# A change to a kernel

A Trainium2 kernel in raw Bass. Each change is traced through the code before it is run; then its result is given, and at the end why.

## The inputs

The reference program's inputs, by name, type and shape:

~~~text
L0_attn_data: float32 [8, 256, 512]
L0_attn_mask: int32 [512, 512]
L0_attn_weight: float32 [512, 512]
L0_attn_bias: float32 [512]
L0_ffn_router_weight: float32 [64, 512]
L0_ffn_router_bias: float32 [64]
L0_ffn_expert_bias: float32 [64, 512]
L1_attn_Wq: float32 [4096, 512]
L1_attn_Wk_down: float32 [256, 512]
L1_attn_Wv_down: float32 [256, 512]
L1_attn_Wk_up: float32 [1024, 256]
L1_attn_Wv_up: float32 [1024, 256]
L1_attn_Wo: float32 [512, 4096]
L1_ffn_gate_w: float32 [1376, 512]
L1_ffn_up_w: float32 [1376, 512]
L1_ffn_down_w: float32 [512, 1376]
L1_ffn_gate_scale: float32 []
L1_ffn_up_scale: float32 []
L1_ffn_down_scale: float32 []
~~~

## The kernel

This version passes the check below. Parts that the changes do not touch are left out, as marked.

~~~python
from contextlib import ExitStack
import concourse.bass as bass
from concourse import mybir
F32 = mybir.dt.float32
F32R = mybir.dt.float32r
I32 = mybir.dt.int32
ALU = mybir.AluOpType
ACT = mybir.ActivationFunctionType
AX_X = mybir.AxisListType.X
P = 128
HID = 512
KC = HID // P
BATCH, SEQ = 8, 256
TOKENS = BATCH * SEQ
TILES = TOKENS // P
EXPERTS = 64
BLOCK = 32
EPS = 1e-5
KV_HEADS = 8
GROUP = 4
HEAD = 128
LATENT = 32
PAIRS = BATCH // 2
PAIR = 2 * SEQ
KV_DOWN, KV_UP = KC * 2 * KV_HEADS * LATENT, 2 * KV_HEADS * HEAD
KV_PIECE = (KV_DOWN + 2 * KV_UP) // TILES
SCALE = float(HEAD) ** -0.5
MASKED = -1.0e30
INTER = 1376
CHUNKS = -(-INTER // P)
GROUPS = TILES // 4
HI, LO = 0, 1
PASSES = ((HI, HI), (LO, HI), (HI, LO))
# ... lines 34 to 36 left out
    first = depth + depth % 2 + 2
# ... lines 38 to 51 left out
        self.half = half
# ... lines 53 to 80 left out
def wait_alone(eng, done, value, ready):
    if not known(value):
        eng.lower_val(value)
    eng.wait_ge(ready, 1)
    eng.wait_ge(done, value)
def tile_of(x, t):
    return x[:, bass.ds(t, 1), :].rearrange("p a f -> p (a f)")
def hi_part(act, parts, src):
    return act.activation(parts[HI], src, ACT.Copy)
def lo_part(dve, parts, src):
    return dve.tensor_tensor(parts[LO], src, parts[HI].bitcast(F32), ALU.subtract)
def build(nc, x_in, mask_t, w0_t, bias0, router_t, router_bias, expert_bias, kv_weights,
          wq_g, wo_g, gate_c, up_c, down_c, scales, out):
    whole = ExitStack()
    def sem(name):
        return whole.enter_context(nc.semaphore(name))
    def sb(name, shape, dt=F32, stack=whole):
        return stack.enter_context(nc.sbuf_tensor(name, shape, dt))
    def ps(name, shape, stack):
        return stack.enter_context(nc.psum_tensor(name, shape, F32))
    def split(name, shape, stack=whole):
        return [sb(name + "_hi", shape, F32R, stack), sb(name + "_lo", shape, F32R, stack)]
    k_scr = nc.dram_tensor("k_scratch", [KV_HEADS, 2, P, TOKENS], F32, kind="Internal").ap()
    v_scr = nc.dram_tensor("v_scratch", [KV_HEADS, PAIRS, 2, P, 4, HEAD], F32, kind="Internal").ap()
# ... lines 105 to 107 left out
        half = sb("half", [P, 1])
# ... lines 109 to 145 left out
        y_done, xb_done, x_done = sem("a_y_done"), sem("a_xb_done"), sem("a_x_done")
# ... lines 147 to 150 left out
            def _(sp):
                def load(t, par):
                    if not known(t) or t >= 2:
                        sp.wait_ge(x_loaded[par], 8 * (t - par))
                    sp.dma_start(x[:, bass.ds(t, 1), :], x_in[bass.ds(t * P, P), :].rearrange("(a p) f -> p a f", a=1)).then_inc(x_loaded[par], 16)
                def load_kv(t, par):
                    if not known(t) or t >= 2:
                        sp.wait_ge(kv_lo, t - 1)
                    sp.dma_start(kv_raw[:, bass.ds(par, 1), :], kv_weights[bass.ds(t, 1), :, :].rearrange("a p n -> p a n")).then_inc(kv_loaded[par], 16)
                def body(i, par, live):
                    if live(0):
                        load(i, par)
                    if live(4):
                        load_kv(i - 4, par)
                skewed(sp, 4, body)
            @block.scalar
            def _(act):
                act.dma_start(mask[:, :, :], mask_t.rearrange("(c p) n -> p c n", p=P)).then_inc(mask_loaded, 16)
                act.dma_start(w_raw[:, :, :], w0_t.rearrange("(c p) n -> p c n", p=P)).then_inc(w_loaded, 16)
                act.dma_start(bias[:, :], bias0.partition_broadcast(P)).then_inc(bias_loaded, 16)
                load_next(act)
                act.wait_ge(masked, 1)
                hi_part(act, [w[:, :, :] for w in w0], w_raw[:, :, :]).then_inc(w_hi_done, 1)
                def body(i, par, live):
                    if live(2):
                        t, pt = i - 2, par
                        act.wait_ge(t_done, t + 1)
                        if not known(t) or t >= 2:
                            act.wait_ge(y_done, t - 1)
                        hi_part(act, [p[:, :, :] for p in ht[pt]], ps_t[:, pt, :].rearrange("p (c n) -> p c n", c=KC)).then_inc(hi_done, 1)
                    if live(1):
                        t, pt = i - 1, (par - 1) % 2
                        if not known(t) or t >= 2:
                            act.wait_ge(t_done, t - 1)
                        ln.activate(act, h[:, pt, :], tile_of(x, t), t).then_inc(h_done, 1)
                    if live(3):
                        t, pt = i - 3, (par - 3) % 2
                        act.wait_ge(kv_loaded[pt], 8 * (t - pt) + 16)
                        hi_part(act, [tile_of(w, t) for w in kv_w], kv_raw[:, pt, :]).then_inc(kv_hi, 1)
                skewed(act, 3, body)
            @block.gpsimd
            def _(pool):
                pool.memset(half[:, :], -0.5).then_inc(zeroed, 1)
                pool.memset(ident[:, :], 0.0).then_inc(zeroed, 1)
                pool.wait_ge(zeroed, 2)
                pool.affine_select(out=ident[:, :], in_=ident[:, :], compare_op=ALU.not_equal, fill=1.0, base=0,
                                   pattern=[[-1, P]], channel_multiplier=1).then_inc(consts, 1)
                pool.wait_ge(consts, 1)
                pool.wait_ge(bias_loaded, 16)
                def body(i, par, live):
                    if live(2):
                        t = i - 2
                        pool.wait_ge(h_done, t + 1)
                        pool.tensor_tensor(tile_of(x, t), tile_of(x, t), bias[:, :], ALU.add).then_inc(xb_done, 1)
                    if live(0):
                        ln.power(pool, i)
                skewed(pool, 2, body)
# ... lines 208 to 308 left out
        top_done, rest_done, inv_done, chosen_done = sem("b_top_done"), sem("b_rest_done"), sem("b_inv_done"), sem("b_chosen_done")
# ... lines 310 to 313 left out
            def _(pool):
                pool.memset(one_zero[:, 0:1], 1.0).then_inc(zeroed, 1)
                pool.wait_ge(zeroed, 1)
                pool.memset(one_zero[:, 1:2], 0.0).then_inc(zeroed, 1)
                pool.wait_ge(zeroed, 2)
                pool.memset(weights.expert_bias[EXPERTS:P, :], 0.0).then_inc(zeroed, 1)
                pool.wait_ge(zeroed, 3)
                pool.memset(chosen[:, :, EXPERTS:P], 0.0).then_inc(zeroed, 1)
                def body(i, par, live):
                    if live(0):
                        ln.power(pool, i)
                skewed(pool, 0, body)
# ... lines 326 to 444 left out
def normalize_for_attention(nc, sem, sb, ps, x, ident, ln, h3):
    with ExitStack() as st:
# ... lines 447 to 451 left out
        with nc.Block() as block:
            @block.gpsimd
            def _(pool):
                def body(i, par, live):
                    if live(0):
                        ln.power(pool, i)
                skewed(pool, 0, body)
            @block.scalar
            def _(act):
                def body(i, par, live):
                    if live(1):
                        t, pt = i - 1, (par - 1) % 2
                        if not known(t) or t >= 2:
                            act.wait_ge(t_done, t - 1)
                        ln.activate(act, h[:, pt, :], tile_of(x, t), t).then_inc(h_done, 1)
                    if live(2):
                        t, pt = i - 2, par
                        act.wait_ge(t_done, t + 1)
                        hi_part(act, [p[:, :, bass.ds(t * P, P)] for p in h3], transposed(pt)).then_inc(hi_done, 1)
                skewed(act, 2, body)
            @block.vector
            def _(dve):
                def body(i, par, live):
                    if live(0):
                        ln.stats(dve, x[:, bass.ds(i, 1), :], i, par)
                    if live(3):
                        t, pt = i - 3, (par - 3) % 2
                        dve.wait_ge(hi_done, t + 1)
                        lo_part(dve, [p[:, :, bass.ds(t * P, P)] for p in h3], transposed(pt)).then_inc(lo_done, 1)
                    if live(0):
                        ln.aggregate(dve, i, par)
                        ln.variance(dve, i, par)
                skewed(dve, 3, body)
            @block.tensor
            def _(pe):
                def body(i, par, live):
                    if live(2):
                        t, pt = i - 2, par
                        pe.wait_ge(h_done, t + 1)
                        if not known(t) or t >= 2:
                            pe.wait_ge(lo_done, t - 1)
                        for c in range(KC):
                            last = pe.transpose(ps_t[:, pt, c * P:(c + 1) * P], h[:, pt, c * P:(c + 1) * P], ident[:, :])
                        last.then_inc(t_done, 1)
                skewed(pe, 2, body)
# ... lines 497 to 505 left out
def keys_and_values(nc, sem, sb, ps, split, ident, h3, kv_w, k_scr, v_scr):
    SPAN = 4 * SEQ
    BANKS, STAGES = 8, 4
    tasks = kv_tasks()
    at = {task: n for n, task in enumerate(tasks)}
# ... lines 511 to 516 left out
    with ExitStack() as st:
# ... lines 518 to 523 left out
        bank = ps("kv_banks", [P, BANKS, HID], st)
# ... lines 525 to 540 left out
        with nc.Block() as block:
            @block.sync
            def _(sp):
                for k, n in enumerate(stage_order):
                    kind, quad, a, b = tasks[n]
                    sp.wait_ge(lo_done, lo_count[n])
                    if k >= STAGES:
                        sp.wait_ge(stored[k % STAGES], 32 * (k // STAGES))
                    for part in (HI, LO):
                        src = stage[k % STAGES][part][:, :].bitcast(F32)
                        if kind == "K":
                            pair = 2 * quad + a
                            sp.dma_start(k_scr[b, part, :, pair * PAIR:(pair + 1) * PAIR], src).then_inc(stored[k % STAGES], 16)
                        else:
                            pair = 2 * quad + a // 4
                            sp.dma_start(v_scr[4 * b:4 * b + 4, pair, part, :, a % 4, :].rearrange("g p d -> p g d"),
                                         src.rearrange("p (g d) -> p g d", g=4)).then_inc(stored[k % STAGES], 16)
                for k in range(STAGES):
                    sp.wait_ge(stored[k], 32 * (len(stage_order) // STAGES))
            @block.scalar
            def _(act):
                for n, (kind, quad, a, b) in enumerate(tasks):
                    act.wait_ge(task_done, n + 1)
                    if kind == "Z":
                        before = [at[("C", q, jp, 1)] for q, jp in [(quad, a // 2 - 2) if a >= 4 else (quad - 1, a // 2 + 2)] if q >= 0]
                        if before:
                            act.wait_ge(task_done, before[0] + 1)
                        act.activation(z[:, a // 2 % 2, :, a % 2, :].rearrange("p h (t l) -> p h t l", t=2),
                                       bank[:, n % BANKS, :].rearrange("p (t h l) -> p h t l", t=2, h=KV_HEADS), ACT.Copy).then_inc(z_done, 1)
                    else:
                        if kind == "C" and quad == 1:
                            act.wait_ge(task_done, at[("K", 0, 1, KV_HEADS - 1) if a < 2 else ("V", 0, 7, 1)] + 1)
                        k = stage_count.get(n, 0)
                        if k >= STAGES:
                            act.wait_ge(stored[k % STAGES], 32 * (k // STAGES))
                        parts, src = outlet(n)
                        hi_part(act, parts, src).then_inc(hi_done, 1)
            @block.vector
            def _(dve):
                for k, n in enumerate(hi_order):
                    dve.wait_ge(hi_done, k + 1)
                    parts, src = outlet(n)
                    lo_part(dve, parts, src).then_inc(lo_done, 1)
            @block.tensor
            def _(pe):
                for n, (kind, quad, a, b) in enumerate(tasks):
                    freed(pe, n)
                    out = bank[:, n % BANKS, :]
                    if kind == "Z":
                        for c in range(KC):
                            for m, (u, v) in enumerate(PASSES):
                                tokens = h3[u][:, c, quad * SPAN:(quad + 1) * SPAN].rearrange("p (n j) -> p n j", j=8)[:, :, a]
                                last = pe.matmul(out, tokens, down_w[v][:, c, :], start=(c == 0 and m == 0), stop=(c == KC - 1 and m == 2))
                    elif kind == "C":
                        pe.wait_ge(z_done, down_count[at[("Z", quad, 2 * a + 1, 0)]])
                        for h in range(4):
                            last = pe.transpose(out[:, h * P:(h + 1) * P], z[:, a % 2, 4 * b + h, :, :].rearrange("p j l -> p (j l)"), ident[:, :])
                    elif kind == "K":
                        if (a, b) == (0, 0):
                            pe.wait_ge(lo_done, lo_count[at[("C", quad, 1, 1)]])
                        for c in range(2):
                            for m, (u, v) in enumerate(PASSES):
                                last = pe.matmul(out, up_w[0][u][:, c, b * HEAD:(b + 1) * HEAD],
                                                 latent[v][:, c, 2 * a:2 * a + 2, :, :].rearrange("p b h m -> p (b h m)"),
                                                 start=(c == 0 and m == 0), stop=(c == 1 and m == 2))
                    else:
                        if (a, b) == (0, 0):
                            pe.wait_ge(lo_done, lo_count[at[("C", quad, 3, 1)]])
                        for c in range(2):
                            for m, (u, v) in enumerate(PASSES):
                                rows = latent[u][:, 2 + c, a // 2, 4 * (a % 2):4 * (a % 2) + 4, :].rearrange("p h m -> p (h m)")
                                last = pe.matmul(out, rows, up_w[1][v][:, c, b * HID:(b + 1) * HID],
                                                 start=(c == 0 and m == 0), stop=(c == 1 and m == 2))
                    last.then_inc(task_done, 1)
def attention(nc, sem, sb, ps, split, x, ident, h3, wq_g, wo_g, k_scr, v_scr):
    HEADS = 2 * GROUP
    with ExitStack() as st:
        wq = split("wq", [P, KC, GROUP * HEAD], st)
        wo = split("wo", [P, GROUP, HID], st)
        raw = sb("w_raw", [P, 4, HID], F32, st)
        q = split("q", [P, GROUP, PAIR], st)
        k = split("k", [P, PAIR], st)
        v = split("v", [P, 4, HEAD], st)
        prob = sb("prob", [P, 2, GROUP, 3 * P], F32, st)
        neg_max = sb("neg_max", [P, 2, GROUP, 2], F32, st)
        row_sum = sb("row_sum", [P, 2, GROUP, 2], F32, st)
        inv_sum = sb("inv_sum", [P, 2, GROUP, 2], F32, st)
        prob_t = split("prob_t", [P, 3, GROUP * P], st)
        o = [split(f"o{n}", [P, 2, GROUP, P], st) for n in range(2)]
        causal = sb("causal", [P, 2 * P], F32, st)
        ps_s = ps("ps_s", [P, 2, HID], st)
        ps_q = ps("ps_q", [P, 2, HID], st)
        ps_t = ps("ps_t", [P, 2, HID], st)
        ps_o = ps("ps_o", [P, 2, HID], st)
        k_loaded, v_loaded, raw_loaded = sem("k_loaded"), sem("v_loaded"), sem("raw_loaded")
        mask_zero, mask_done = sem("mask_zero"), sem("mask_done")
        w_hi, w_lo = sem("w_hi"), sem("w_lo")
        s_done = sem("s_done")
        scored = sem("scored")
        exped, inv_done, normed = sem("exped"), sem("inv_done"), sem("normed")
        q_done, q_hi, q_read = sem("q_done"), sem("q_hi"), sem("q_read")
        t_done, t_hi, t_lo = sem("pt_done"), sem("pt_hi"), sem("pt_lo")
        pv_done, o_hi, o_lo = sem("pv_done"), sem("o_hi"), sem("o_lo")
        y_done, y_read = sem("y_done"), sem("y_read")
        UNITS = PAIRS * KV_HEADS
        LAST = KV_HEADS - 1
        def groups(eng, group):
            group(0, True, False)
            with eng.Fori(1, LAST) as g:
                group(g, False, False)
            group(LAST, False, True)
        with nc.Block() as block:
            @block.sync
            def _(sp):
                def load_raw(src, sets):
                    if not known(sets) or sets >= 1:
                        sp.wait_ge(w_lo, 4 * sets)
                    sp.dma_start(raw[:, :, :], src).then_inc(raw_loaded, 16)
                def group(g, first, last):
                    for p in range(PAIRS):
                        u = PAIRS * g + p
                        if not (first and p == 0):
                            sp.wait_ge(s_done, HEADS * u)
                        for part in (HI, LO):
                            sp.dma_start(k[part][:, :].bitcast(F32), k_scr[bass.ds(g, 1), part, :, p * PAIR:(p + 1) * PAIR].rearrange("a p n -> p (a n)")).then_inc(k_loaded, 16)
                        if not (first and p == 0):
                            sp.wait_ge(pv_done, 4 * u)
                        for part in (HI, LO):
                            sp.dma_start(v[part][:, :, :].bitcast(F32), v_scr[bass.ds(g, 1), p, part, :, :, :].rearrange("a p t d -> p (a t) d")).then_inc(v_loaded, 16)
                        if p == 0:
                            load_raw(wo_g[bass.ds(g, 1), :, :, :].rearrange("a p h n -> p (a h) n"), 2 * g + 1)
                        if p == 1 and not last:
                            load_raw(wq_g[bass.ds(g + 1, 1), :, :, :].rearrange("a p c n -> p (a c) n"), 2 * g + 2)
                load_raw(wq_g[0, :, :, :], 0)
                groups(sp, group)
            @block.gpsimd
            def _(pool):
                pool.memset(causal[:, :], 0.0).then_inc(mask_zero, 1)
                pool.wait_ge(mask_zero, 1)
                pool.affine_select(out=causal[:, P:2 * P], in_=causal[:, P:2 * P], compare_op=ALU.is_ge, fill=MASKED, base=0,
                                   pattern=[[-1, P]], channel_multiplier=1).then_inc(mask_done, 1)
                def group(g, first, last):
                    for p in range(PAIRS):
                        for b in range(2):
                            for h in range(GROUP):
                                wait_alone(pool, inv_done, HEADS * (PAIRS * g + p) + GROUP * b + h + 1, mask_done)
                                pool.tensor_scalar(prob[:, b, h, 0:P], prob[:, b, h, 0:P], inv_sum[:, b, h, 0:1], 1.0, ALU.mult, ALU.mult)
                                pool.tensor_scalar(prob[:, b, h, P:3 * P], prob[:, b, h, P:3 * P], inv_sum[:, b, h, 1:2], 1.0,
                                                   ALU.mult, ALU.mult).then_inc(normed, 1)
                groups(pool, group)
            @block.scalar
            def _(act):
                def query_hi(h, count):
                    act.wait_ge(q_done, count)
                    hi_part(act, [w[:, h, :] for w in q], ps_q[:, h % 2, :]).then_inc(q_hi, 1)
                def weight_hi(w, n, sets):
                    if n == 0:
                        act.wait_ge(raw_loaded, 16 * sets + 16)
                    hi_part(act, [part[:, n, :] for part in w], raw[:, n, :]).then_inc(w_hi, 1)
                def group(g, first, last):
                    for p in range(PAIRS):
                        u = PAIRS * g + p
                        start = first and p == 0
                        more = not (last and p == PAIRS - 1)
                        for b in range(2):
                            for h in range(GROUP):
                                act.wait_ge(scored, HEADS * u + GROUP * b + h + 1)
                                act.activation(prob[:, b, h, 0:P], prob[:, b, h, 0:P], ACT.Exp, scale=-1.0,
                                               bias=neg_max[:, b, h, 0:1], accum_out=row_sum[:, b, h, 0:1])
                                act.activation(prob[:, b, h, P:3 * P], prob[:, b, h, P:3 * P], ACT.Exp, scale=-1.0,
                                               bias=neg_max[:, b, h, 1:2], accum_out=row_sum[:, b, h, 1:2]).then_inc(exped, 1)
                        def query(h):
                            if more:
                                query_hi(h, GROUP * (u + 1) + h + 1)
                            if p == 0:
                                if h == 0 and not first:
                                    act.wait_ge(y_done, 4 * u)
                                weight_hi(wo, h, 2 * g + 1)
                        def prob_hi(b, blk):
                            act.wait_ge(t_done, 6 * u + 3 * b + blk + 1)
                            if not (start and b == 0):
                                act.wait_ge(pv_done, 4 * u + 2 * b - 1 + (blk > 0))
                            hi_part(act, [w[:, blk, :] for w in prob_t], ps_t[:, (b + blk) % 2, :]).then_inc(t_hi, 1)
                        def out_hi(b, half):
                            act.wait_ge(pv_done, 4 * u + 2 * b + half + 1)
                            if not start:
                                act.wait_ge(y_done, 4 * (u - 1) + 2 * b + half + 1)
                            hi_part(act, [w[:, half, :, :].rearrange("p h n -> p (h n)") for w in o[b]], ps_o[:, half, :]).then_inc(o_hi, 1)
                        query(0)
                        prob_hi(0, 0)
                        prob_hi(0, 1)
                        query(1)
                        prob_hi(0, 2)
                        out_hi(0, 0)
                        out_hi(0, 1)
                        query(2)
                        prob_hi(1, 0)
                        prob_hi(1, 1)
                        query(3)
                        prob_hi(1, 2)
                        out_hi(1, 0)
                        out_hi(1, 1)
                        if p == 2 and not last:
                            act.wait_ge(q_done, GROUP * (u + 2))
                            for n in range(4):
                                weight_hi(wq, n, 2 * g + 2)
                for n in range(4):
                    weight_hi(wq, n, 0)
                for h in range(GROUP):
                    query_hi(h, h + 1)
                groups(act, group)
            @block.vector
            def _(dve):
                def query_lo(h, count):
                    dve.wait_ge(q_hi, count)
                    lo_part(dve, [w[:, h, :] for w in q], ps_q[:, h % 2, :]).then_inc(q_read, 1)
                def weight_lo(w, n, sets):
                    dve.wait_ge(w_hi, 4 * sets + n + 1)
                    lo_part(dve, [part[:, n, :] for part in w], raw[:, n, :]).then_inc(w_lo, 1)
                def group(g, first, last):
                    for p in range(PAIRS):
                        u = PAIRS * g + p
                        start = first and p == 0
                        more = not (last and p == PAIRS - 1)
                        def score(b, h):
                            if not start and h == 0:
                                dve.wait_ge(t_done, 6 * (u - 1) + 3 * b + 3)
                            wait_alone(dve, s_done, HEADS * u + GROUP * b + h + 1, mask_done)
                            dve.tensor_tensor_reduce(out=prob[:, b, h, 0:P], in0=ps_s[:, h % 2, 0:P], in1=causal[:, P:2 * P], scale=-SCALE,
                                                     scalar=3.0e38, op0=ALU.add, op1=ALU.min, accum_out=neg_max[:, b, h, 0:1])
                            dve.tensor_tensor_reduce(out=prob[:, b, h, P:3 * P], in0=ps_s[:, h % 2, 2 * P:4 * P], in1=causal[:, :], scale=-SCALE,
                                                     scalar=3.0e38, op0=ALU.add, op1=ALU.min, accum_out=neg_max[:, b, h, 1:2]).then_inc(scored, 1)
                        def inverse(b, h):
                            dve.wait_ge(exped, HEADS * u + GROUP * b + h + 1)
                            dve.reciprocal(inv_sum[:, b, h, :], row_sum[:, b, h, :]).then_inc(inv_done, 1)
                        def query(h):
                            if more:
                                query_lo(h, GROUP * (u + 1) + h + 1)
                            if p == 0:
                                weight_lo(wo, h, 2 * g + 1)
                        def prob_lo(b, blk):
                            dve.wait_ge(t_hi, 6 * u + 3 * b + blk + 1)
                            lo_part(dve, [w[:, blk, :] for w in prob_t], ps_t[:, (b + blk) % 2, :]).then_inc(t_lo, 1)
                        def out_lo(b, half):
                            dve.wait_ge(o_hi, 4 * u + 2 * b + half + 1)
                            lo_part(dve, [w[:, half, :, :].rearrange("p h n -> p (h n)") for w in o[b]], ps_o[:, half, :]).then_inc(o_lo, 1)
                        def add(b, half):
                            dve.wait_ge(y_done, 4 * u + 2 * b + half + 1)
                            t = 4 * p + 2 * b + half
                            dve.tensor_tensor(x[:, t, :], ps_q[:, half, :], x[:, t, :], ALU.add).then_inc(y_read, 1)
                        for h in range(3):
                            score(0, h)
                        inverse(0, 0)
                        score(0, 3)
                        inverse(0, 1)
                        score(1, 0)
                        inverse(0, 2)
                        score(1, 1)
                        score(1, 2)
                        inverse(0, 3)
                        score(1, 3)
                        for h in range(GROUP):
                            inverse(1, h)
                        query(0)
                        prob_lo(0, 0)
                        prob_lo(0, 1)
                        query(1)
                        prob_lo(0, 2)
                        out_lo(0, 0)
                        out_lo(0, 1)
                        query(2)
                        prob_lo(1, 0)
                        prob_lo(1, 1)
                        query(3)
                        prob_lo(1, 2)
                        out_lo(1, 0)
                        out_lo(1, 1)
                        split_next = p == 2 and not last
                        for n in range(4):
                            add(n // 2, n % 2)
                            if split_next and n < 2:
                                weight_lo(wq, 2 * n, 2 * g + 2)
                                weight_lo(wq, 2 * n + 1, 2 * g + 2)
                for n in range(4):
                    weight_lo(wq, n, 0)
                for h in range(GROUP):
                    query_lo(h, h + 1)
                groups(dve, group)
            @block.tensor
            def _(pe):
                def project_query(h, pair):
                    for c in range(KC):
                        for n, (a, b) in enumerate(PASSES):
                            last = pe.matmul(ps_q[:, h % 2, :], wq[a][:, c, h * HEAD:(h + 1) * HEAD], h3[b][:, c, pair * PAIR:(pair + 1) * PAIR],
                                             start=(c == 0 and n == 0), stop=(c == KC - 1 and n == 2))
                    last.then_inc(q_done, 1)
                def group(g, first, last):
                    for p in range(PAIRS):
                        u = PAIRS * g + p
                        start = first and p == 0
                        more = not (last and p == PAIRS - 1)
                        def scores(b):
                            for h in range(GROUP):
                                n = HEADS * u + GROUP * b + h
                                if not start or b or h >= 2:
                                    pe.wait_ge(scored, n - 1)
                                for half in range(2):
                                    at = (2 * b + half) * P
                                    for m, (i, j) in enumerate(PASSES):
                                        done = pe.matmul(ps_s[:, h % 2, 2 * P * half:2 * P * (half + 1)], q[i][:, h, at:at + P],
                                                         k[j][:, b * SEQ:(b + 1) * SEQ], start=(m == 0), stop=(m == 2))
                                done.then_inc(s_done, 1)
                        def query(h):
                            if not more:
                                return
                            if h == 0 and p == PAIRS - 1:
                                pe.wait_ge(w_lo, 4 * (2 * g + 2) + 4)
                            if h < 2:
                                if not start:
                                    pe.wait_ge(y_read, 4 * u - 1 + h)
                            else:
                                pe.wait_ge(q_read, GROUP * (u + 1) + h - 1)
                            project_query(h, (p + 1) % PAIRS)
                        def flip(b, blk):
                            n = 6 * u + 3 * b + blk
                            if blk == 0:
                                pe.wait_ge(normed, HEADS * u + GROUP * (b + 1))
                            if not start or b or blk == 2:
                                pe.wait_ge(t_lo, n - 1)
                            for h in range(GROUP):
                                done = pe.transpose(ps_t[:, (b + blk) % 2, h * P:(h + 1) * P], prob[:, b, h, blk * P:(blk + 1) * P], ident[:, :])
                            done.then_inc(t_done, 1)
                        def values(b):
                            if b == 0:
                                pe.wait_ge(v_loaded, 32 * u + 32)
                            for half, blocks in enumerate((((0, 0),), ((1, 0), (2, 1)))):
                                if not (start and b == 0):
                                    pe.wait_ge(o_lo, 4 * u + 2 * b - 1 + half)
                                for n, (blk, tile) in enumerate(blocks):
                                    pe.wait_ge(t_lo, 6 * u + 3 * b + blk + 1)
                                    for m, (i, j) in enumerate(PASSES):
                                        done = pe.matmul(ps_o[:, half, :], v[i][:, 2 * b + tile, :], prob_t[j][:, blk, :],
                                                         start=(n == 0 and m == 0), stop=(n == len(blocks) - 1 and m == 2))
                                done.then_inc(pv_done, 1)
                        def output(b, half):
                            if b == 0 and half == 0 and p == 0:
                                pe.wait_ge(w_lo, 4 * (2 * g + 1) + 4)
                            if b == 0:
                                if more:
                                    pe.wait_ge(q_read, GROUP * (u + 1) + 3 + half)
                                else:
                                    pe.wait_ge(y_read, 4 * u - 1 + half)
                            else:
                                pe.wait_ge(y_read, 4 * u + 1 + half)
                            pe.wait_ge(o_lo, 4 * u + 2 * b + half + 1)
                            for h in range(GROUP):
                                for m, (i, j) in enumerate(PASSES):
                                    done = pe.matmul(ps_q[:, half, :], o[b][i][:, half, h, :], wo[j][:, h, :],
                                                     start=(h == 0 and m == 0), stop=(h == GROUP - 1 and m == 2))
                            done.then_inc(y_done, 1)
                        pe.wait_ge(k_loaded, 32 * u + 32)
                        pe.wait_ge(q_read, GROUP * (u + 1))
                        scores(0)
                        scores(1)
                        query(0)
                        flip(0, 0)
                        flip(0, 1)
                        query(1)
                        flip(0, 2)
                        values(0)
                        query(2)
                        flip(1, 0)
                        flip(1, 1)
                        query(3)
                        flip(1, 2)
                        values(1)
                        for n in range(4):
                            output(n // 2, n % 2)
                pe.wait_ge(w_lo, 4)
                for h in range(GROUP):
                    if h >= 2:
                        pe.wait_ge(q_read, h - 1)
                    project_query(h, 0)
                groups(pe, group)
def feed_forward(nc, sem, sb, ps, split, x, ident, ln, gate_c, up_c, down_c, scales, out):
    with ExitStack() as st:
        gate = split("gate", [P, CHUNKS, KC, P], st)
        up = split("up", [P, CHUNKS, KC, P], st)
        down = split("down", [P, CHUNKS, HID], st)
        raw = [sb(f"f_raw{n}", [P, HID], F32, st) for n in range(3)]
        h = sb("h3n", [P, 4, HID], F32, st)
# ... lines 932 to 943 left out
        down_used, y_done, x_done, stored = sem("f_down_used"), sem("f_y_done"), sem("f_x_done"), sem("f_stored")
        LAST = GROUPS - 1
        weights = (gate, up, down)
        FLIP = 2 * CHUNKS
        def groups(eng, group):
            group(0, True, False)
            with eng.Fori(1, LAST) as g:
                group(g, False, False)
            group(LAST, False, True)
# ... lines 953 to 956 left out
        with nc.Block() as block:
            @block.sync
            def _(sp):
                sp.dma_start(scale[:, :], scales.partition_broadcast(P)).then_inc(scale_loaded, 16)
                for c in range(CHUNKS):
                    for n, src in enumerate((gate_c, up_c, down_c)):
                        if c:
                            sp.wait_ge(w_lo, 3 * (c - 1) + n + 1)
                        sp.dma_start(raw[n][:, :], src[c, :, :]).then_inc(raw_loaded[n], 16)
                def group(g, first, last):
                    for tt in range(4):
                        t = 4 * g + tt
                        sp.wait_ge(x_done, t + 1)
                        sp.dma_start(out[bass.ds(t * P, P), :].rearrange("(a p) f -> p a f", a=1), x[:, bass.ds(t, 1), :]).then_inc(stored, 16)
                groups(sp, group)
                sp.wait_ge(stored, 16 * TILES)
            @block.gpsimd
            def _(pool):
                def group(g, first, last):
                    for tt in range(4):
                        ln.power(pool, 4 * g + tt)
                groups(pool, group)
            @block.scalar
            def _(act):
                def flipped(g):
                    for tt in range(4):
                        act.wait_ge(t_done, 4 * g + tt + 1)
                        ring = tt if known(g) and g == 0 else (FLIP + tt) % 4
                        hi_part(act, [w[:, :, tt * P:(tt + 1) * P] for w in ht], ps_r[:, ring, :].rearrange("p (c n) -> p c n", c=KC)).then_inc(h_hi, 1)
                def weight_hi(c):
                    for n, w in enumerate(weights):
                        act.wait_ge(raw_loaded[n], 16 * (c + 1))
                        hi_part(act, piece(w, c), raw[n][:, :]).then_inc(w_hi, 1)
                def group(g, first, last):
                    for c in range(CHUNKS):
                        at = CHUNKS * g + c
                        if first and c + 1 < CHUNKS:
                            weight_hi(c + 1)
                        act.wait_ge(gate_done, at + 1)
                        if not (first and c == 0):
                            act.wait_ge(inner_lo, at)
                        act.activation(act_buf[:, :], ps_r[:, 2 * c % 4, :], ACT.Silu, scale=scale[:, 0:1]).then_inc(silu_done, 1)
                        act.wait_ge(prod_done, at + 1)
                        if c >= 2:
                            act.wait_ge(down_used, (CHUNKS - 1) * g + c - 1)
                        elif not first:
                            act.wait_ge(y_done, 4 * g)
                        hi_part(act, [w[:, :] for w in inner[c % 2]], act_buf[:, :]).then_inc(inner_hi, 1)
                    if not last:
                        flipped(g + 1)
                act.wait_ge(scale_loaded, 16)
                weight_hi(0)
                flipped(0)
                groups(act, group)
            @block.vector
            def _(dve):
# ... lines 1013 to 1022 left out
                def flipped(g):
                    for tt in range(4):
                        dve.wait_ge(h_hi, 4 * g + tt + 1)
                        ring = tt if known(g) and g == 0 else (FLIP + tt) % 4
                        lo_part(dve, [w[:, :, tt * P:(tt + 1) * P] for w in ht], ps_r[:, ring, :].rearrange("p (c n) -> p c n", c=KC)).then_inc(h_lo, 1)
                def weight_lo(c):
                    for n, w in enumerate(weights):
                        dve.wait_ge(w_hi, 3 * c + n + 1)
                        lo_part(dve, piece(w, c), raw[n][:, :]).then_inc(w_lo, 1)
                def group(g, first, last):
                    for c in range(CHUNKS):
                        at = CHUNKS * g + c
                        if first and c + 1 < CHUNKS:
                            weight_lo(c + 1)
                        if not last and 2 <= c < 6:
                            normalize(g + 1, c - 2)
                        dve.wait_ge(up_done, at + 1)
                        dve.wait_ge(silu_done, at + 1)
                        dve.scalar_tensor_tensor(act_buf[:, :], ps_r[:, (2 * c + 1) % 4, :], scale[:, 1:2], act_buf[:, :],
                                                 ALU.mult, ALU.mult).then_inc(prod_done, 1)
                        dve.wait_ge(inner_hi, at + 1)
                        lo_part(dve, [w[:, :] for w in inner[c % 2]], act_buf[:, :]).then_inc(inner_lo, 1)
                    if not last:
                        flipped(g + 1)
                    for tt in range(4):
                        t = 4 * g + tt
                        dve.wait_ge(y_done, t + 1)
                        tile = x[:, bass.ds(t, 1), :].rearrange("p a f -> p (a f)")
                        dve.scalar_tensor_tensor(tile, ps_y[:, tt, :], scale[:, 2:3], tile, ALU.mult, ALU.add).then_inc(x_done, 1)
                dve.wait_ge(scale_loaded, 16)
                for tt in range(4):
# ... lines 1054 to 1058 left out
            def _(pe):
                def flip(g):
                    for tt in range(4):
                        pe.wait_ge(h_done, 4 * g + tt + 1)
                        ring = tt if known(g) and g == 0 else (FLIP + tt) % 4
                        if not known(g) or g >= 1:
                            pe.wait_ge((silu_done, prod_done)[tt % 2], CHUNKS * g - (1 if tt < 2 else 0))
                        for c in range(KC):
                            last = pe.transpose(ps_r[:, ring, c * P:(c + 1) * P], h[:, tt, c * P:(c + 1) * P], ident[:, :])
                        last.then_inc(t_done, 1)
                def project(w, c, bank, done):
                    for k in range(KC):
                        for n, (a, b) in enumerate(PASSES):
                            last = pe.matmul(ps_r[:, bank, :], w[a][:, c, k, :], ht[b][:, k, :], start=(k == 0 and n == 0), stop=(k == KC - 1 and n == 2))
                    last.then_inc(done, 1)
                def multiply_down(g, c, first):
                    pe.wait_ge(inner_lo, CHUNKS * g + c + 1)
# ... lines 1076 to 1133 left out
def kernel(**inputs):
# ... lines 1135 to 1138 left out
    args = [nc.dram_tensor(name, a.shape, mybir.dt.from_np(a.dtype), kind="ExternalInput").ap() for name, a in arrays.items()]
    out = nc.dram_tensor("out", (TOKENS, HID), F32, kind="ExternalOutput").ap()
# ... lines 1141 to 1144 left out
~~~

## The check

Each version is built for the chip and then run in the instruction-level simulator with its race detector on. The run must end, and the outputs must be finite and agree with the reference within bounds. A version can fail by a data race, a semaphore race, a deadlock, NaN or inf, wrong values, a read of memory that it has not written, or a refusal by the build. The simulator fills memory that was never written with NaN and refuses most reads of bytes that still belong to an earlier tile.

## Change 1, to the kernel above

~~~diff
--- before.py
+++ after.py
@@ -618,8 +618,10 @@
         wq = split("wq", [P, KC, GROUP * HEAD], st)
         wo = split("wo", [P, GROUP, HID], st)
         raw = sb("w_raw", [P, 4, HID], F32, st)
-        q = split("q", [P, GROUP, PAIR], st)
-        k = split("k", [P, PAIR], st)
+        q_first = sb("q_first", [P, GROUP, 2, P], F32, st)
+        q_second = split("q_second", [P, GROUP, 2, P], st)
+        k = split("k", [P, 2, SEQ], st)
+        k_first = sb("k_first", [P, 2, P], F32, st)
         v = split("v", [P, 4, HEAD], st)
         prob = sb("prob", [P, 2, GROUP, 3 * P], F32, st)
         neg_max = sb("neg_max", [P, 2, GROUP, 2], F32, st)
@@ -634,6 +636,7 @@
         ps_o = ps("ps_o", [P, 2, HID], st)
         k_loaded, v_loaded, raw_loaded = sem("k_loaded"), sem("v_loaded"), sem("raw_loaded")
         mask_zero, mask_done = sem("mask_zero"), sem("mask_done")
+        k_joined = sem("k_joined")
         w_hi, w_lo = sem("w_hi"), sem("w_lo")
         s_done = sem("s_done")
         scored = sem("scored")
@@ -662,7 +665,7 @@
                         if not (first and p == 0):
                             sp.wait_ge(s_done, HEADS * u)
                         for part in (HI, LO):
-                            sp.dma_start(k[part][:, :].bitcast(F32), k_scr[bass.ds(g, 1), part, :, p * PAIR:(p + 1) * PAIR].rearrange("a p n -> p (a n)")).then_inc(k_loaded, 16)
+                            sp.dma_start(k[part][:, :, :].rearrange("p b n -> p (b n)").bitcast(F32), k_scr[bass.ds(g, 1), part, :, p * PAIR:(p + 1) * PAIR].rearrange("a p n -> p (a n)")).then_inc(k_loaded, 16)
                         if not (first and p == 0):
                             sp.wait_ge(pv_done, 4 * u)
                         for part in (HI, LO):
@@ -681,9 +684,15 @@
                                    pattern=[[-1, P]], channel_multiplier=1).then_inc(mask_done, 1)
                 def group(g, first, last):
                     for p in range(PAIRS):
+                        u = PAIRS * g + p
+                        pool.wait_ge(k_loaded, 32 * u + 32)
+                        if not (first and p == 0):
+                            pool.wait_ge(s_done, HEADS * u)
+                        parts = [w[:, :, 0:P].bitcast(F32) for w in k]
+                        pool.tensor_tensor(k_first[:, :, :], parts[HI], parts[LO], ALU.add).then_inc(k_joined, 1)
                         for b in range(2):
                             for h in range(GROUP):
-                                wait_alone(pool, inv_done, HEADS * (PAIRS * g + p) + GROUP * b + h + 1, mask_done)
+                                wait_alone(pool, inv_done, HEADS * u + GROUP * b + h + 1, mask_done)
                                 pool.tensor_scalar(prob[:, b, h, 0:P], prob[:, b, h, 0:P], inv_sum[:, b, h, 0:1], 1.0, ALU.mult, ALU.mult)
                                 pool.tensor_scalar(prob[:, b, h, P:3 * P], prob[:, b, h, P:3 * P], inv_sum[:, b, h, 1:2], 1.0,
                                                    ALU.mult, ALU.mult).then_inc(normed, 1)
@@ -692,7 +701,9 @@
             def _(act):
                 def query_hi(h, count):
                     act.wait_ge(q_done, count)
-                    hi_part(act, [w[:, h, :] for w in q], ps_q[:, h % 2, :]).then_inc(q_hi, 1)
+                    by_tile = ps_q[:, h % 2, :].rearrange("p (b t n) -> p b t n", b=2, t=2)
+                    act.activation(q_first[:, h, :, :], by_tile[:, :, 0, :], ACT.Copy)
+                    hi_part(act, [w[:, h, :, :] for w in q_second], by_tile[:, :, 1, :]).then_inc(q_hi, 1)
                 def weight_hi(w, n, sets):
                     if n == 0:
                         act.wait_ge(raw_loaded, 16 * sets + 16)
@@ -731,19 +742,19 @@
                         prob_hi(0, 1)
                         query(1)
                         prob_hi(0, 2)
+                        query(2)
                         out_hi(0, 0)
                         out_hi(0, 1)
-                        query(2)
                         prob_hi(1, 0)
                         prob_hi(1, 1)
                         query(3)
                         prob_hi(1, 2)
-                        out_hi(1, 0)
-                        out_hi(1, 1)
                         if p == 2 and not last:
                             act.wait_ge(q_done, GROUP * (u + 2))
                             for n in range(4):
                                 weight_hi(wq, n, 2 * g + 2)
+                        out_hi(1, 0)
+                        out_hi(1, 1)
                 for n in range(4):
                     weight_hi(wq, n, 0)
                 for h in range(GROUP):
@@ -753,7 +764,12 @@
             def _(dve):
                 def query_lo(h, count):
                     dve.wait_ge(q_hi, count)
-                    lo_part(dve, [w[:, h, :] for w in q], ps_q[:, h % 2, :]).then_inc(q_read, 1)
+                    by_tile = ps_q[:, h % 2, :].rearrange("p (b t n) -> p b t n", b=2, t=2)
+                    lo_part(dve, [w[:, h, :, :] for w in q_second], by_tile[:, :, 1, :]).then_inc(q_read, 1)
+                def add(u, p, b, half):
+                    dve.wait_ge(y_done, 4 * u + 2 * b + half + 1)
+                    t = 4 * p + 2 * b + half
+                    dve.tensor_tensor(x[:, t, :], ps_q[:, half, :], x[:, t, :], ALU.add).then_inc(y_read, 1)
                 def weight_lo(w, n, sets):
                     dve.wait_ge(w_hi, 4 * sets + n + 1)
                     lo_part(dve, [part[:, n, :] for part in w], raw[:, n, :]).then_inc(w_lo, 1)
@@ -784,48 +800,47 @@
                         def out_lo(b, half):
                             dve.wait_ge(o_hi, 4 * u + 2 * b + half + 1)
                             lo_part(dve, [w[:, half, :, :].rearrange("p h n -> p (h n)") for w in o[b]], ps_o[:, half, :]).then_inc(o_lo, 1)
-                        def add(b, half):
-                            dve.wait_ge(y_done, 4 * u + 2 * b + half + 1)
-                            t = 4 * p + 2 * b + half
-                            dve.tensor_tensor(x[:, t, :], ps_q[:, half, :], x[:, t, :], ALU.add).then_inc(y_read, 1)
-                        for h in range(3):
+                        for h in range(GROUP):
                             score(0, h)
-                        inverse(0, 0)
-                        score(0, 3)
-                        inverse(0, 1)
-                        score(1, 0)
-                        inverse(0, 2)
-                        score(1, 1)
-                        score(1, 2)
-                        inverse(0, 3)
-                        score(1, 3)
+                        if not start:
+                            add(u - 1, (p - 1) % PAIRS, 1, 1)
+                        for h in range(GROUP):
+                            inverse(0, h)
+                        for h in range(GROUP):
+                            score(1, h)
+                        query(0)
                         for h in range(GROUP):
                             inverse(1, h)
-                        query(0)
                         prob_lo(0, 0)
                         prob_lo(0, 1)
                         query(1)
                         prob_lo(0, 2)
+                        query(2)
                         out_lo(0, 0)
                         out_lo(0, 1)
-                        query(2)
                         prob_lo(1, 0)
                         prob_lo(1, 1)
                         query(3)
                         prob_lo(1, 2)
+                        split_next = p == 2 and not last
+                        if split_next:
+                            weight_lo(wq, 0, 2 * g + 2)
+                            weight_lo(wq, 1, 2 * g + 2)
+                        add(u, p, 0, 0)
                         out_lo(1, 0)
+                        if split_next:
+                            weight_lo(wq, 2, 2 * g + 2)
                         out_lo(1, 1)
-                        split_next = p == 2 and not last
-                        for n in range(4):
-                            add(n // 2, n % 2)
-                            if split_next and n < 2:
-                                weight_lo(wq, 2 * n, 2 * g + 2)
-                                weight_lo(wq, 2 * n + 1, 2 * g + 2)
+                        if split_next:
+                            weight_lo(wq, 3, 2 * g + 2)
+                        add(u, p, 0, 1)
+                        add(u, p, 1, 0)
                 for n in range(4):
                     weight_lo(wq, n, 0)
                 for h in range(GROUP):
                     query_lo(h, h + 1)
                 groups(dve, group)
+                add(UNITS - 1, PAIRS - 1, 1, 1)
             @block.tensor
             def _(pe):
                 def project_query(h, pair):
@@ -844,11 +859,9 @@
                                 n = HEADS * u + GROUP * b + h
                                 if not start or b or h >= 2:
                                     pe.wait_ge(scored, n - 1)
-                                for half in range(2):
-                                    at = (2 * b + half) * P
-                                    for m, (i, j) in enumerate(PASSES):
-                                        done = pe.matmul(ps_s[:, h % 2, 2 * P * half:2 * P * (half + 1)], q[i][:, h, at:at + P],
-                                                         k[j][:, b * SEQ:(b + 1) * SEQ], start=(m == 0), stop=(m == 2))
+                                pe.matmul(ps_s[:, h % 2, 0:P], q_first[:, h, b, :], k_first[:, b, :], start=True, stop=True)
+                                for m, (i, j) in enumerate(PASSES):
+                                    done = pe.matmul(ps_s[:, h % 2, 2 * P:4 * P], q_second[i][:, h, b, :], k[j][:, b, :], start=(m == 0), stop=(m == 2))
                                 done.then_inc(s_done, 1)
                         def query(h):
                             if not more:
@@ -898,24 +911,26 @@
                                     done = pe.matmul(ps_q[:, half, :], o[b][i][:, half, h, :], wo[j][:, h, :],
                                                      start=(h == 0 and m == 0), stop=(h == GROUP - 1 and m == 2))
                             done.then_inc(y_done, 1)
-                        pe.wait_ge(k_loaded, 32 * u + 32)
+                        pe.wait_ge(k_joined, u + 1)
                         pe.wait_ge(q_read, GROUP * (u + 1))
                         scores(0)
+                        query(0)
                         scores(1)
-                        query(0)
                         flip(0, 0)
                         flip(0, 1)
                         query(1)
                         flip(0, 2)
+                        query(2)
                         values(0)
-                        query(2)
                         flip(1, 0)
                         flip(1, 1)
                         query(3)
                         flip(1, 2)
+                        output(0, 0)
                         values(1)
-                        for n in range(4):
-                            output(n // 2, n % 2)
+                        output(0, 1)
+                        output(1, 0)
+                        output(1, 1)
                 pe.wait_ge(w_lo, 4)
                 for h in range(GROUP):
                     if h >= 2:
~~~

### Trace

1. The diff, in order.
 - Allocation: `q`, a pair [P,4,512], becomes `q_first` F32 [P,4,2,128] plus the pair `q_second`. `k` is reshaped to [P,2,256] and `k_first` F32 [P,2,128] is added.
 - New semaphore `k_joined`.
 - SP: the `k` load goes through a flattening rearrange.
 - Pool: waits on `k_loaded` and `s_done`, then an add into `k_first`.
 - ACT: `query_hi` becomes two activations. `query(2)` moves ahead of `out_hi(0,*)`, and the `wq` high split ahead of `out_hi(1,*)`.
 - DVE: `query_lo` covers only `q_second`, `add` is hoisted, scores and inverses are regrouped, and `add(…,1,1)` slips into the next unit.
 - PE: new score matmuls and a `k_joined` wait; `query(0)`, `query(2)` and `output(0,0)` move earlier.

2. Shapes and space. The old `q` is 2·4·512·4 = 16384 B per partition. The new ones are 4096 + 8192 = 12288 B, and `k_first` adds 1024 B. The total falls by 3072 B. `by_tile` splits 512 as (b 2, t 2, n 128), so column (2b+t)·128 is the old `at`, with t in the role of `half`. `q_first[:, h, b, :]` is [128,128] and `k_first[:, b, :]` is [128,128], both F32. `k[j][:, b, :]` is [128,256], the old `b*SEQ:(b+1)*SEQ`.

3. Do the new score columns cover what DVE reads? `score` reads `ps_s[:, h % 2, 0:P]` and `2P:4P`, and PE writes exactly 0:P and 2P:4P. Columns P:2P are no longer written, and nothing printed reads them. The F32 matmul has start and stop in one instruction, and the next group's `start` clears only the bank's flags, not data, as the Trainium skill's PSUM page states. The finished 0:P sum therefore survives. Values: `k_first` = HI + LO restores the key, and `q_first` is the unsplit query, so the product is at least as precise as three passes.

4. Who writes `k_first` before the first read? For u=0, Pool waits `k_loaded` >= 32 (two DMAs of 16), adds, and increments `k_joined` to 1. PE waits `k_joined, u + 1` = 1. For u=1 Pool waits 64 and `s_done` >= 8, so the u=0 matmuls have finished with `k_first`. For u=31 the values are 1024, 248 and 32. Operands are all SBUF, equal shapes, F32 views; Pool touches no PSUM here.

5. PE dropped its direct `k_loaded` wait. Is its read of `k` still ordered? Pool's add starts after `k_loaded`, and PE starts after that add completes, so the order carries over. Could SP overwrite `k` while Pool still reads it? SP waits `s_done` >= 8u before loading unit u; those increments come from PE after `k_joined` reached u, hence after Pool's read of unit u-1. Both DMAs of one unit share `k_loaded`, but the next two are issued only after these have landed, so 32u+32 cannot be met early by later increments.

6. ACT's first activation in `query_hi` carries no increment. Is `q_first` covered? The second activation raises `q_hi`, DVE then raises `q_read`, and PE waits `q_read, GROUP * (u + 1)`. The Trainium skill gives ACT a strict FIFO queue, but warns about same-engine read-after-write without a semaphore, which is not the case here: the second activation does not read the first's output. Completion of an earlier ACT write behind a later one's increment is the same reliance that `exped` has for `row_sum[:, b, h, 0:1]`, and both write through the same pipe in issue order.

7. PE's `query(0)` now precedes `scores(1)`. Does it let the next query overwrite `q` too early? PE itself only writes `ps_q[:, 0]`. ACT's `query(0)` stands after the eight pairs of exps, each pair waiting `scored` up to 8u+8. Each `scored` follows its `s_done`, so all of `scores(1)` has read `q_first[:, 0, 1, :]` and `q_second`. DVE's low part waits `q_hi`, later still. The suspected race closes there.

8. Bank reuse in `ps_q`. `query(0)` waits `y_read` >= 4u-1, the adds through (1,0) of unit u-1, whose bank is 0. Bank 1 still holds output (1,1); `query(1)` waits `y_read` >= 4u, which is the deferred add. `query(2)` waits `q_read` >= 4u+5, `query(3)` 4u+6. `output(0,0)` waits 4u+7, so `query(2)` has been read out of bank 0. `output(0,1)` waits 4u+8. `output(1,0)` and `(1,1)` wait `y_read` 4u+1 and 4u+2. In the last unit `output(0,*)` waits 4u-1 and 4u, both provided by then.

9. Can the deferred add deadlock? In unit u DVE does `score(0,0..3)` before `add(u-1,…,1,1)`. PE's `scores(0)` needs only `scored`, `q_read` and `k_joined`; its h=2 wait is met by DVE's h=0 score. The add waits `y_done` 4u, and `output(1,1)` of u-1 waited only 4(u-1)+2 reads and `o_lo` 4u. PE is already past it. `query(0)` needs no deferred add. Across the Fori edge u=4g, p=0 gives `(p - 1) % PAIRS` = 3, t = 15: right. After the last group `add(UNITS - 1, PAIRS - 1, 1, 1)` waits 128 and finishes x tile 15.

10. Middle of a unit. PE `query(2)` waits only on DVE's `query(0)`, which comes after score(1,3) and ACT's `query(0)`; ACT's depends on PE's early `query(0)`. `values(0)` waits `t_lo` from `prob_lo(0,*)`; `prob_lo(0,2)` precedes DVE `query(2)`, and that waits for a PE query issued before `values(0)`. No cycle. `inverse(1,*)` after DVE `query(0)` feeds Pool, needed first at `flip(1,0)`.

11. Tail, p=2, g=0, u=2. ACT waits `q_done` >= 16: 4 initial + 12, the last from `query(3)`, before `flip(1,2)`. It splits `wq` with `raw_loaded` >= 48, sent by SP at p=1 after `w_lo` >= 8. DVE does `weight_lo` 0 and 1, then `add(u,p,0,0)` on `y_done` 9. PE's `output(0,0)` needs `o_lo` 9, already raised. `values(1)` needs `o_lo` 9 and 10, also raised; then ACT `out_hi(1,0)`, DVE `out_lo(1,0)`, `weight_lo` 2, `out_lo(1,1)`, `weight_lo` 3. `add(u,p,0,1)` follows `output(0,1)`, and `add(u,p,1,0)` follows `output(1,0)`, whose waits are 9 reads and `o_lo` 11. At p=3 PE `query(0)` waits `w_lo` 12, raised here.

12. Regrouped softmax state. `score(b,0)` waits `t_done` 6(u-1)+3b+3, so `prob[:, b]` of the prior unit is transposed; that flip waited `normed`, so Pool has finished with `inv_sum[:, b]`. `inverse(0,*)` waits `exped`, and ACT's exps need only `scored`. Nothing waits on an inverse before its place.

13. `__init__`, `power`, `freed` and other unseen helpers are not touched by the diff. Weighing: no fault found. The riskiest new access is ACT's overwrite of the query for the next pair while `scores(1)` comes after `query(0)` on PE; `act.wait_ge(scored, HEADS * u + GROUP * b + h + 1)` for all eight heads closes it. The residual doubt is a builder rule on the F32 matmul or the counts of the waits. The forecast is that the version passes.

Verdict before the run: it passes the check (chance of passing: 88 in 100).

### Result

The version passed the check.

## Why change 1 passed

A near version failed with a data race:

~~~text
PsumBankConflict: PSUM bank conflict (core 0): DVE READ(ps_q) and the earlier Activation READ(ps_q) both use PSUM bank 2, partitions 0-31, and nothing orders them: the earlier instruction is Activation instruction #269 and engine DVE is only synchronized with Activation instructions through #268.
Prior Instruction I-4243 : ACT Activation out=[dt.float32@q_first_set:[[1024, 128], [1, 256]]] in=[dt.float32@ps_q_set:[[1024, 128], [256, 2], [1, 128]], 0, 1, 0] func=ActivationFunctionType.Copy  update:S[q_copied]++1
[cut]
~~~

From that version to this one:

~~~diff
--- before.py
+++ after.py
@@ -642,5 +642,5 @@
         scored = sem("scored")
         exped, inv_done, normed = sem("exped"), sem("inv_done"), sem("normed")
-        q_done, q_hi, q_copied, q_read = sem("q_done"), sem("q_hi"), sem("q_copied"), sem("q_read")
+        q_done, q_hi, q_read = sem("q_done"), sem("q_hi"), sem("q_read")
         t_done, t_hi, t_lo = sem("pt_done"), sem("pt_hi"), sem("pt_lo")
         pv_done, o_hi, o_lo = sem("pv_done"), sem("o_hi"), sem("o_lo")
@@ -703,6 +703,6 @@
                     act.wait_ge(q_done, count)
                     by_tile = ps_q[:, h % 2, :].rearrange("p (b t n) -> p b t n", b=2, t=2)
+                    act.activation(q_first[:, h, :, :], by_tile[:, :, 0, :], ACT.Copy)
                     hi_part(act, [w[:, h, :, :] for w in q_second], by_tile[:, :, 1, :]).then_inc(q_hi, 1)
-                    act.activation(q_first[:, h, :, :], by_tile[:, :, 0, :], ACT.Copy).then_inc(q_copied, 1)
                 def weight_hi(w, n, sets):
                     if n == 0:
@@ -873,5 +873,4 @@
                                     pe.wait_ge(y_read, 4 * u - 1 + h)
                             else:
-                                pe.wait_ge(q_copied, GROUP * (u + 1) + h - 1)
                                 pe.wait_ge(q_read, GROUP * (u + 1) + h - 1)
                             project_query(h, (p + 1) % PAIRS)
@@ -902,5 +901,4 @@
                             if b == 0:
                                 if more:
-                                    pe.wait_ge(q_copied, GROUP * (u + 1) + 3 + half)
                                     pe.wait_ge(q_read, GROUP * (u + 1) + 3 + half)
                                 else:
@@ -915,5 +913,4 @@
                             done.then_inc(y_done, 1)
                         pe.wait_ge(k_joined, u + 1)
-                        pe.wait_ge(q_copied, GROUP * (u + 1))
                         pe.wait_ge(q_read, GROUP * (u + 1))
                         scores(0)
@@ -938,5 +935,4 @@
                 for h in range(GROUP):
                     if h >= 2:
-                        pe.wait_ge(q_copied, h - 1)
                         pe.wait_ge(q_read, h - 1)
                     project_query(h, 0)
~~~

The fragile place is `query_hi`. Two ACT instructions and one DVE instruction read the same bank, `ps_q[:, h % 2, :]`; disjoint columns do not help. The rule comes from the message, and the Trainium skill's PSUM page agrees: ScalarE and VectorE may not access one bank and quadrant together, reads included.

`act.activation(q_first[:, h, :, :], by_tile[:, :, 0, :], ACT.Copy)` is issued first, and the increment sits on the later `hi_part(...).then_inc(q_hi, 1)`. ACT is a strict FIFO, so the simulator counts the copy as done once `q_hi` rises. DVE's `dve.wait_ge(q_hi, count)` before `lo_part` therefore covers both ACT reads.

In the near version the copy followed `hi_part` and raised `q_copied`, for which only PE waited. The message says so: the copy into `q_first_set` is Activation #269 and DVE is synchronized only through #268, likely that `hi_part`. The DVE read is likely `lo_part` in `query_lo`; the message names only `READ(ps_q)`. Bank 2 fits slot 0 of `ps_q`, after the two banks of `ps_s`.

With the copy first, `q_read` follows `q_hi` and so implies both ACT reads, so dropping the `q_copied` waits on PE loses nothing. By the skill page the near version's overlap could corrupt reads on a chip (not run).

The trace in hindsight. Steps 6 to 11 carry the forecast. Step 6 follows the chain from the second activation through `q_hi` to `q_read`, but asks only whether `q_first` is covered for PE. That DVE's `lo_part` reads the bank the copy reads, and that the copy's place before `hi_part` prevents the conflict, is in no step. Its words "both write through the same pipe in issue order" rest on an analogy with `exped`; the strict FIFO it cites is the better ground.

The recounted values agree: 3072 B saved, `q_read` 4u+5 to 4u+8, `y_done` 128 at the end, `w_lo` 12. The run settles step 13's doubts, that the build takes the F32 matmul and that the wait counts hold in the simulator.

To carry over. When one PSUM read on an engine is split into two, check that the increment another engine waits for before touching that bank sits on the later of the two or follows it, as `q_read` follows `q_hi`, even if both only read and use different columns.
